# A change to a kernel

A Trainium2 kernel in raw Bass. Each change is traced through the code before it is run; then its result is given, and at the end why.

## The inputs

From the reference program:

~~~python
kernel_name = 'mk_macaron_d1_jaxref_r8_393d83'
_drawn_inputs = setup_inputs
def setup_inputs(seed: int=0):
    np.random.seed(seed)
    _w = jnp.asarray
    def _L0_attn_setup():
        import math
        import jax, jax.numpy as jnp
        import numpy as np
        BATCH, LENGTH, D_MODEL, D_STATE = (8, 256, 128, 64)
        DT_MIN, DT_MAX = (0.001, 0.1)
        key = jax.random.key(seed)
        k1, k2, k3, k4 = jax.random.split(key, 4)
        x = jax.random.normal(k1, (BATCH, LENGTH, D_MODEL), dtype=jnp.float32)
        log_dt = jax.random.uniform(k2, (D_MODEL,), dtype=jnp.float32) * (math.log(DT_MAX) - math.log(DT_MIN)) + math.log(DT_MIN)
        scale = 1.0 / math.sqrt(D_STATE)
        B = jax.random.normal(k3, (D_MODEL, D_STATE), dtype=jnp.float32) * scale
        C = jax.random.normal(k4, (D_MODEL, D_STATE), dtype=jnp.float32) * scale
        D = jnp.ones((D_MODEL,), dtype=jnp.float32)
        return {'x': x, 'log_dt': log_dt, 'B': B, 'C': C, 'D': D}
    _L0_attn_in = _L0_attn_setup()
    def _L0_ffn_setup():
        import jax, jax.numpy as jnp
        import numpy as np
        N_EMBD = 128
        N_EXPERTS = 8
        TOP_K = 2
        B, T = (4, 256)
        key = jax.random.key(seed)
        ks = jax.random.split(key, 8)
        C, E, H = (N_EMBD, N_EXPERTS, 4 * N_EMBD)
        s_in = 1.0 / np.sqrt(C)
        s_hid = 1.0 / np.sqrt(H)
        x = jax.random.normal(ks[0], (B, T, C), dtype=jnp.float32)
        W1 = jax.random.uniform(ks[1], (E, C, H), minval=-s_in, maxval=s_in, dtype=jnp.float32)
        b1 = jax.random.uniform(ks[2], (E, H), minval=-s_in, maxval=s_in, dtype=jnp.float32)
        W2 = jax.random.uniform(ks[3], (E, H, C), minval=-s_hid, maxval=s_hid, dtype=jnp.float32)
        b2 = jax.random.uniform(ks[4], (E, C), minval=-s_hid, maxval=s_hid, dtype=jnp.float32)
        Wg = jax.random.uniform(ks[5], (C, E), minval=-s_in, maxval=s_in, dtype=jnp.float32)
        bg = jax.random.uniform(ks[6], (E,), minval=-s_in, maxval=s_in, dtype=jnp.float32)
        return {'x': x, 'W1': W1, 'b1': b1, 'W2': W2, 'b2': b2, 'Wg': Wg, 'bg': bg}
    _L0_ffn_in = _L0_ffn_setup()
    _d = {'L0_attn_x': _L0_attn_in['x'], 'L0_attn_log_dt': _L0_attn_in['log_dt'], 'L0_attn_B': _L0_attn_in['B'], 'L0_attn_C': _L0_attn_in['C'], 'L0_attn_D': _L0_attn_in['D'], 'L0_ffn_W1': _L0_ffn_in['W1'], 'L0_ffn_b1': _L0_ffn_in['b1'], 'L0_ffn_W2': _L0_ffn_in['W2'], 'L0_ffn_b2': _L0_ffn_in['b2'], 'L0_ffn_Wg': _L0_ffn_in['Wg'], 'L0_ffn_bg': _L0_ffn_in['bg']}
    _x0 = _d['L0_attn_x']
    _d['L0_attn_x'] = jax.random.normal(jax.random.fold_in(jax.random.key(seed), 1), (16, 256, 128), dtype=_x0.dtype)
    del _x0
    return _d
def setup_inputs(seed=0):
    import zlib
    import numpy as np
    out = dict(_drawn_inputs(seed))
    spreads = {'L0_attn_D': (1.0, 0.2)}
    factors = {'L0_attn_log_dt': 64.0,
     'L0_attn_B': 64.0,
     'L0_attn_C': 64.0,
     'L0_ffn_b1': 5.063,
     'L0_ffn_b2': 4.234}
    for name, (base, spread) in spreads.items():
        noise = np.random.default_rng([zlib.crc32(name.encode()), seed]).standard_normal(out[name].shape)
        drawn = base * np.exp(spread * noise) if base else spread * noise
        out[name] = jnp.asarray(drawn.astype(out[name].dtype))
    for name, factor in factors.items():
        out[name] = (out[name] * factor).astype(out[name].dtype)
    return out
~~~

## The kernel

This version passes the check below. Parts that the changes do not touch are left out, as marked.

~~~python
import concourse.bass as bass
from concourse import mybir
from contextlib import ExitStack
P = 128
BATCH, LENGTH, D = 16, 256, 128
N_STATE = 64
E, HID, TOP_K = 8, 512, 2
HC = HID // P
NT = BATCH * LENGTH // P
G = 2
TG = NT // G
# ... lines 12 to 24 stand in the diff
KPAD = LENGTH + P
CB = 32
TC = 16
T_PARTS = D // TC
T_PLACES = T_PARTS - 1
def toeplitz_place(part, g):
    return part if part not in (0, T_PARTS - 1) else (0 if part else (0 if g == 0 else 2))
def conv_blocks(g):
    return [0, 1, 2, 3] if g == 0 else [1, 2, 3, 0]
def run_rounds(eng, base, blocks, straight=False):
    if straight:
        for r in range(ROUNDS):
            blocks(base + r * ROUND, r, r == 0, r == ROUNDS - 1)
        return
    blocks(base, 0, True, False)
    with eng.Fori(1, ROUNDS - 1) as r:
        blocks(r * ROUND + base, r, False, False)
    blocks(base + (ROUNDS - 1) * ROUND, ROUNDS - 1, False, True)
def block_steps(base, end):
    return [(u, base + u) for u in range(NB - (ROUNDS - 1) * ROUND if end else ROUND)]
NORMS = {("router", 0, 0): TG, ("router", 0, 1): TG, ("conv_a", 1, 1): TG // 2, ("conv_b", 1, 1): TG // 2,
         ("router", 1, 0): TG, ("router", 1, 1): TG}
HALVES = {"conv_a": range(TG // 2), "conv_b": range(TG // 2, TG), "router": range(TG)}
# ... lines 48 to 58 stand in the diff
    F32, F16, BF16, I32, U32 = mybir.dt.float32, mybir.dt.float16, mybir.dt.bfloat16, mybir.dt.int32, mybir.dt.uint32
    ALU, ACT, AX = mybir.AluOpType, mybir.ActivationFunctionType, mybir.AxisListType
    RMAX = bass.bass_isa.ReduceOp.max
    with ExitStack() as ctx:
        def sb(name, shape, dt=F32):
            return ctx.enter_context(nc.sbuf_tensor(name, shape, dt))
        def sem(name):
# ... lines 66 to 77 stand in the diff
        b1rows = sb("b1rows", [P, P], F16)
        b2rows = sb("b2rows", [P, D], BF16)
        sel = sb("sel", [P, E * HC], F16)
        sel3 = sb("sel3", [P, E], F16)
# ... lines 82 to 84 left out
        ident16 = sb("ident16", [P, P], F16)
        before16 = sb("before16", [P, P], F16)
        ones16 = sb("ones16", [P, P], F16)
        back16 = sb("back16", [P, P], F16)
# ... lines 89 to 100 stand in the diff
        xnt = between[:, 1536:1536 + 2 * P].rearrange("p (a c) -> p a c", a=2)
        TE = TG * E
        mv = sb("mv", [P, NT, 2])
# ... lines 104 to 106 left out
        xm = sb("xm", [P, 2, D])
# ... lines 108 to 110 left out
        oh = sb("oh", [P, TOP_K, TE], F16)
        ohk = [oh[:, k, :].rearrange("p (t e) -> p t e", e=E) for k in range(TOP_K)]
        chosen = sb("chosen", [P, TOP_K, TE])
        slotf = sb("slotf", [P, TOP_K, TG])
        ohs = sb("ohs", [P, TG, E], F16)
# ... lines 116 to 122 left out
        cnti = sb("cnti", [P, E], I32)
        ends = sb("ends", [P, E])
        slots = sb("slots", [P, LAYERS * G, TOP_K, TG], I32)
        prob = sb("prob", [P, LAYERS * G, TOP_K, TG])
        et1 = between[0:1, 1024:1024 + NB * E].rearrange("p (j e) -> p j e", e=E)
        et2 = sb("et2", [1, NB])
        etab = sb("etab", [1, LAYERS * G * NB], I32)
        prio = sb("prio", [P, E])
# ... lines 131 to 139 stand in the diff
            used[0] += n
            assert used[0] <= T_PLACES * TC * LENGTH
            return tview[:, used[0] - n:used[0]]
        w1st, w2st = scratch(E * HID), scratch(E * HID)
        w1chunk = lambda k: w1st.rearrange("p (e k q) -> p e k q", e=E, k=HC)[:, :, k, :]
        w2chunk = lambda k: w2st.rearrange("p (e k c) -> p e k c", e=E, k=HC)[:, :, k, :]
        w1part = lambda s, k: w1p[s][k].rearrange("p (e q) -> p e q", e=E)
# ... lines 147 to 153 stand in the diff
        kdiag = scratch(P)
        onesf = scratch(P)
        dcol = scratch(1)
        wparts = scratch(5)
        b1f, b2f = scratch(P), scratch(D)
        bank = [ctx.enter_context(nc.psum_tensor(f"bank{i}", [P, 512], F32)) for i in range(8)]
        HB, XB, YB = bank[0:4], bank[4:6], bank[6:8]
        CVB, CBK = HB, YB
        LG = XB[0]
        s_x = sems("s_x", 4)
        s_w1, s_w2, s_b1, s_b2, s_wg, s_s4 = (sem(n) for n in ("s_w1", "s_w2", "s_b1", "s_b2", "s_wg", "s_s4"))
        s_bzero = sem("s_bzero")
        s_zero = sem("s_zero")
        s_zfill = sem("s_zfill")
# ... lines 168 to 174 left out
        s_wready = sem("s_wready")
        s_kin = sem("s_kin")
# ... lines 177 to 183 stand in the diff
        s_kinv = sem("s_kinv")
        s_kinvc = sem("s_kinvc")
# ... lines 186 to 200 left out
        s_route = sem("s_route")
        s_scat = sems("s_scat", SC_SEMS)
        s_xs = sems("s_xs", XS_RING)
        s_xt = sem("s_xt")
        s_xtc = sem("s_xtc")
        s_h = sem("s_h")
        s_relu = sem("s_relu")
        s_hl = sem("s_hl")
# ... lines 209 to 216 stand in the diff
        s_revc = sem("s_revc")
        s_cv = sem("s_cv")
        s_cve = sem("s_cve")
        s_out = sem("s_out")
# ... lines 221 to 226 stand in the diff
            XQ = NT // 4
            sp.dma_start(xa[:, 0:XQ, :], x_t[:, 0:XQ, :]).then_inc(s_x[0], 16)
            sp.dma_start(xa[:, XQ:2 * XQ, :], x_t[:, XQ:2 * XQ, :]).then_inc(s_x[1], 16)
            sp.dma_start(wgs[:, :], wg).then_inc(s_wg, 16)
            sp.dma_start(bgs[:, :], bg.rearrange("(a e) -> a e", a=1).to_broadcast([P, E])).then_inc(s_wg, 16)
            sp.dma_start(xa[:, 2 * XQ:3 * XQ, :], x_t[:, 2 * XQ:3 * XQ, :]).then_inc(s_x[2], 16)
            sp.dma_start(xa[:, 3 * XQ:, :], x_t[:, 3 * XQ:, :]).then_inc(s_x[3], 16)
            sp.dma_start(w1st.rearrange("p (e h) -> p e h", e=E), w1.rearrange("e c h -> c e h")).then_inc(s_w1, 16)
            sp.dma_start(w2st.rearrange("p (j c) -> p j c", c=D),
                         w2.rearrange("e (k p) c -> p (e k) c", k=HC)).then_inc(s_w2, 16)
            def load_toeplitz(channel, count, place, signal):
# ... lines 238 to 264 stand in the diff
                        if toeplitz and start and u == ROUND - 1:
                            sp.wait_ge(s_kst, 16)
                            sp.wait_ge(s_kinvc, 1)
                        if toeplitz and not start and not end:
# ... lines 269 to 288 stand in the diff
            done = [0]
            def link(ins):
                done[0] += 1
# ... lines 292 to 297 stand in the diff
            nc.gpsimd.affine_select(out=ident[:, :], in_=ident[:, :], compare_op=ALU.not_equal, fill=1.0,
                                    base=0, pattern=[[-1, P]], channel_multiplier=1).then_inc(s_const, 1)
            link(nc.gpsimd.memset(ident16[:, :], 0.0))
            nc.gpsimd.affine_select(out=ident16[:, :], in_=ident16[:, :], compare_op=ALU.not_equal, fill=1.0,
                                    base=0, pattern=[[-1, P]], channel_multiplier=1).then_inc(s_const, 1)
# ... lines 303 to 308 stand in the diff
            link(nc.gpsimd.memset(before16[:, :], 1.0))
            nc.gpsimd.affine_select(out=before16[:, :], in_=before16[:, :], compare_op=ALU.is_gt, fill=0.0,
                                    base=0, pattern=[[1, P]], channel_multiplier=-1).then_inc(s_const, 1)
            link(nc.gpsimd.memset(segm[:, :, :], 1.0))
            nc.gpsimd.memset(segm[:, :, 0:1], 0.0).then_inc(s_const, 1)
            nc.gpsimd.iota(prio[:, :], pattern=[[-1, E]], base=E, channel_multiplier=0,
                           allow_small_or_imprecise_dtypes=True).then_inc(s_const, 1)
            nc.gpsimd.iota(tstart[:, :, :], pattern=[[BR, NB], [0, E]], base=0, channel_multiplier=0,
                           allow_small_or_imprecise_dtypes=True).then_inc(s_const, 1)
            nc.gpsimd.iota(nar, pattern=[[1, N_STATE]], base=1, channel_multiplier=0,
                           allow_small_or_imprecise_dtypes=True).then_inc(s_const, 1)
            nc.gpsimd.iota(kramp, pattern=[[1, LENGTH]], base=0, channel_multiplier=0,
# ... lines 321 to 323 left out
            link(nc.gpsimd.affine_select(out=sel[:, :], in_=sel[:, :], compare_op=ALU.not_equal, fill=1.0,
                                         base=0, pattern=[[-1, E * HC]], channel_multiplier=1))
            nc.gpsimd.affine_select(out=sel[:, :], in_=sel[:, :], compare_op=ALU.not_equal, fill=1.0,
                                    base=-32, pattern=[[-1, E * HC]], channel_multiplier=1).then_inc(s_const, 1)
            link(nc.gpsimd.memset(sel3[:, :], 0.0))
            for row in (0, 32, 64):
                ins = nc.gpsimd.affine_select(out=sel3[:, :], in_=sel3[:, :], compare_op=ALU.not_equal, fill=1.0,
                                              base=-row, pattern=[[-1, E]], channel_multiplier=1)
                if row < 64:
                    link(ins)
# ... lines 334 to 394 stand in the diff
            act.dma_start(sbt, s4_b).then_inc(s_s4, 16)
            act.dma_start(sct, s4_c).then_inc(s_s4, 16)
            act.dma_start(dcol, s4_d.rearrange("(d a) -> d a", a=1)).then_inc(s_s4, 16)
# ... lines 398 to 404 stand in the diff
            for row in (0, 32, 64):
                act.dma_start(b2f[row:row + E, :], b2).then_inc(s_b2, 16)
            LOWER, UPPER = range(TG // 2), range(TG // 2, TG)
            def normalise(kind, layer, g, tiles=None):
                def copy(m):
# ... lines 410 to 412 left out
                    nc.scalar.activation(xnt[:, m % 2, :], CBK[m % 2][:, 0:P], ACT.Copy).then_inc(s_xntc, 1)
                gate_tile = lg_of(layer, g) * TG
                tiles = HALVES[kind] if tiles is None else tiles
                for i in tiles:
                    n = norm_base(kind, layer, g) + i - HALVES[kind][0]
# ... lines 418 to 420 left out
                    if kind == "router" and i >= XN_RING:
                        act.wait_ge(s_xnt, gate_tile + i - XN_RING + 1)
                    nc.scalar.activation(xn[:, n % XN_RING, :], xa[:, g * TG + i, :], ACT.Identity,
                                         scale=rstd[:, i:i + 1], bias=nmr[:, i:i + 1]).then_inc(s_xn, 1)
                    if kind == "router" and i > tiles[0]:
                        copy(gate_tile + i - 1)
                if kind == "router":
                    copy(gate_tile + tiles[-1])
            def router_exps(layer, g):
                q = lg_of(layer, g)
# ... lines 431 to 433 left out
                nc.scalar.activation(m2[:, :], mt[:, :], ACT.Exp).then_inc(s_rexp, 1)
            def reversed_copies(g):
# ... lines 436 to 443 stand in the diff
                    nc.scalar.activation(w1part(0, k), w1chunk(k), ACT.Copy,
                                         scale=wsc[:, 2:3]).then_inc(s_wh, 1)
                for k in range(HC):
                    nc.scalar.activation(w2part(0, k), w2chunk(k), ACT.Copy,
                                         scale=wsc[:, 3:4]).then_inc(s_wh, 1)
            def kernel_power(n):
                nc.scalar.activation(kexp[:, bass.ds(n, 1), :].rearrange("p a l -> p (a l)"), kramp, ACT.Exp,
                                     scale=loga[:, bass.ds(n, 1)]).then_inc(s_kexp, 1)
            def experts(layer, g, kernel=False):
                base = lg_of(layer, g) * NB
                def copy_xt(n, v):
                    act.wait_ge(s_xt, n + 1)
                    if not first(n, 2):
                        act.wait_ge(s_h, 2 * n - 2)
                    nc.scalar.activation(xt[:, v % 2, :], XB[v % 2][:, 0:BR].bitcast(F16), ACT.Copy).then_inc(s_xtc, 1)
# ... lines 459 to 463 left out
                        nc.scalar.activation(hh[:, v % 2, j * 512:(j + 1) * 512], HB[2 * (v % 2) + j][:, :],
                                             ACT.Relu).then_inc(s_relu, 1)
# ... lines 466 to 472 stand in the diff
                copy_xt(base, base)
                def blocks(n0, r, start, end):
# ... lines 475 to 481 stand in the diff
                        if powers:
                            kernel_powers(u, 0)
                        relu(n0 + u, v)
                        if powers:
                            kernel_powers(u, 1)
                        if not start or u:
                            output(n0 + u - 1, v - 1)
                run_rounds(act, base, blocks)
                output(base + NB - 1, base + NB - 1)
# ... lines 491 to 493 left out
            act.wait_ge(s_kt, 1)
            nc.scalar.activation(th, dta, ACT.Tanh, scale=0.5).then_inc(s_ac, 1)
            router_exps(0, 0)
            normalise("router", 0, 1, LOWER)
# ... lines 498 to 500 left out
            act.wait_ge(s_kt, 2)
            experts(0, 0, kernel=True)
# ... lines 503 to 514 left out
        def _(dve):
            V = nc.vector
            done = [0]
            def link(ins):
                done[0] += 1
                ins.then_inc(s_chain, 1)
                dve.wait_ge(s_chain, done[0])
            def x_loaded(t):
                if t % (NT // 4) == 0:
                    dve.wait_ge(s_x[t // (NT // 4)], 16)
# ... lines 525 to 553 left out
            def split_tiles(kind, layer, g, tiles=None):
                tiles = HALVES[kind] if tiles is None else tiles
# ... lines 556 to 565 left out
            def route(layer, g, beside=()):
# ... lines 567 to 587 left out
                V.tensor_tensor(ohs[:, :, :], ohk[0], ohk[1], ALU.add).then_inc(s_oh, 1)
# ... lines 589 to 591 left out
                before = CBK[0][:, 0:TE].rearrange("p (t e) -> p t e", e=E)
# ... lines 593 to 603 left out
                dve.wait_ge(s_xl, norm_base("router", layer, g) + TG)
# ... lines 605 to 613 left out
                V.tensor_copy(slots[:, q, :, :], slotf[:, :, :]).then_inc(s_route, 1)
# ... lines 615 to 619 left out
            def weight_maxima(i):
                st, half = (w1st, w2st)[i // 2], E * HID // 2
# ... lines 622 to 630 left out
            def bias_rows():
# ... lines 632 to 637 left out
                V.tensor_tensor(wsc[:, 7:8], wsc[:, 2:3], wsc[:, 3:4], ALU.mult).then_inc(s_kin, 1)
# ... lines 639 to 643 left out
                link(V.tensor_scalar(b2f, b2f, wsc[:, 7:8], None, ALU.mult))
                for rows in (96, 64, 32):
                    if rows < 96:
                        link(V.tensor_tensor(b2f[0:rows, :], b2f[0:rows, :], b2rows[0:rows, :], ALU.subtract))
                    link(V.tensor_copy(b2rows[0:rows, :], b2f[0:rows, :]))
            def weights_low(part, chunk, scale, i, ks):
                for k in ks:
                    dve.wait_ge(s_wh, i * HC + k + 1)
                    V.scalar_tensor_tensor(part(1, k), chunk(k), scale, part(0, k),
                                           ALU.mult, ALU.subtract).then_inc(s_wready, 1)
            def kernel_rates():
                dve.wait_ge(s_const, 17)
                dve.wait_ge(s_ac, 1)
                V.tensor_scalar(dta, nar, dtt, -0.5, ALU.mult, ALU.mult).then_inc(s_kt, 1)
                dve.wait_ge(s_kt, 1)
            def kernel_arguments():
# ... lines 660 to 662 left out
                link(V.tensor_scalar(rden, th, -1.0, 1.0, ALU.mult, ALU.add))
                link(V.reciprocal(kw, rden))
                link(V.scalar_tensor_tensor(rden, th, -4.0, kw, ALU.mult, ALU.mult))
                link(V.tensor_tensor(rden, rden, rn, ALU.mult))
                link(V.tensor_tensor(rden, rden, sbt, ALU.mult))
# ... lines 668 to 682 stand in the diff
                link(V.tensor_scalar(kal.bitcast(I32), kmx.bitcast(I32), EXPONENT, EXPONENT, ALU.bitwise_and, ALU.bitwise_xor))
                link(V.tensor_scalar(kiv.bitcast(I32), kmx.bitcast(I32), EXPONENT, None, ALU.bitwise_and))
                link(V.tensor_scalar(kiv, kiv, 0.5, None, ALU.mult))
                V.tensor_scalar(kdiag, ident[:, :], kiv, None, ALU.mult).then_inc(s_kdiag, 1)
                link(V.tensor_scalar(kpad[:, P:, 0], kacc, kal, None, ALU.mult))
                V.scalar_tensor_tensor(kpad[:, P:, 1], kacc, kal, kpad[:, P:, 0], ALU.mult, ALU.subtract).then_inc(s_kpad, 1)
            def experts(layer, g, kernel=False, beside=None):
                base = lg_of(layer, g) * NB
                def split(n, v):
                    for j in range(2):
                        half = slice(j * 512, (j + 1) * 512)
                        dve.wait_ge(s_relu, 2 * n + j + 1)
                        V.scalar_tensor_tensor(hl[:, v % 2, half], HB[2 * (v % 2) + j][:, :], 0.0, hh[:, v % 2, half],
                                               ALU.max, ALU.subtract).then_inc(s_hl, 1)
                def output(n, v):
                    dve.wait_ge(s_ya, n + 1)
                    y = YB[v % 2][:, :].rearrange("p (a s c) -> p a s c", a=2, s=2)
# ... lines 700 to 712 stand in the diff
                output(base + NB - 1, base + NB - 1)
# ... lines 714 to 726 stand in the diff
                    combine(1, 0, [i - 1])
            BATCH_TILES = 4
            def first_conv_input(i):
                if i == 0:
                    dve.wait_ge(s_kinv, 1)
                    V.tensor_copy(kinv[:, :], CBK[1][:, 0:D]).then_inc(s_kinvc, 1)
                if 1 <= i <= TG:
                    combine(0, 0, [i - 1])
                b, step = divmod(i - 1 - BATCH_TILES, BATCH_TILES)
                if 0 <= b < TG // BATCH_TILES:
# ... lines 737 to 742 left out
                    if step >= 2:
# ... lines 744 to 748 left out
                        for i, c in enumerate(two):
                            ins = V.tensor_scalar(xm[:, i, :], xa[:, c, :], rstd[:, c:c + 1], nmr[:, c:c + 1],
# ... lines 751 to 756 left out
            def old_parts_scattered(groups):
                for k in range(SC_SEMS):
                    dve.wait_ge(s_scat[k], 16 * groups * (TG * TOP_K // SC_SEMS))
# ... lines 760 to 762 left out
            def conv_output(g, order):
                for i in order:
                    cb = conv_blocks(g)[i]
                    n = g * (D // CB) + i
                    dve.wait_ge(s_cv, n + 1)
                    tmp = cvt[:, n % 2, :].rearrange("p (t c) -> p t c", c=CB)
                    scale = kinv[:, cb * CB:(cb + 1) * CB].rearrange("p (a c) -> p a c", a=1).to_broadcast([P, TG, CB])
                    V.tensor_tensor(tmp, CVB[n % 4][:, :].rearrange("p (t c) -> p t c", c=CB), scale, ALU.mult).then_inc(s_cve, 1)
                    dve.wait_ge(s_cve, n + 1)
                    dst = xa[:, g * TG:(g + 1) * TG, cb * CB:(cb + 1) * CB]
                    link(V.tensor_tensor(dst, dst, tmp, ALU.add))
            ALL, LOWER, UPPER, BLOCKS = range(TG), range(TG // 2), range(TG // 2, TG), range(D // CB)
            statistics(0, LOWER, x_loaded)
            deviations(0, LOWER)
# ... lines 777 to 786 left out
            split_tiles("router", 0, 1, LOWER)
# ... lines 788 to 794 left out
            scale_prob(0, 2)
            experts(0, 0, kernel=True)
# ... lines 797 to 813 stand in the diff
            split_tiles("router", 1, 0)
            route(1, 0, beside=(lambda: conv_output(1, [0]), lambda: conv_output(1, [1])))
            conv_output(1, [2, 3])
            for cols in (LOWER, UPPER):
# ... lines 818 to 824 left out
            combine(1, 1, ALL)
        @block.tensor
        def _(pe):
            def mm(o, a, b, start, stop):
                return nc.tensor.matmul(o, lhsT=a, rhs=b, start=start, stop=stop)
            def logits(layer, g):
                q = lg_of(layer, g)
                def product(n):
                    t = n - q * TG
                    pe.wait_ge(s_xntc, n + 1)
                    mm(LG[:, t * E:(t + 1) * E], xnt[:, n % 2, :], wgs[:, :], True, True).then_inc(s_gate, 1)
                if q:
                    pe.wait_ge(s_route, q)
                if layer:
                    pe.wait_ge(s_revc, G * (TG // 2))
                for t in range(TG):
# ... lines 841 to 845 left out
                    nc.tensor.transpose(CBK[n % 2][:, 0:P], xn[:, m % XN_RING, :], ident[:, :]).then_inc(s_xnt, 1)
# ... lines 847 to 858 left out
            def experts(layer, g, prepare_output=None):
                base = lg_of(layer, g) * NB
                pe.wait_ge(s_route, (layer + 1) * G)
                def front(n, v):
                    pe.wait_ge(s_xs[v % XS_RING], (n - v % XS_RING) * (16 // XS_RING) + 16)
# ... lines 864 to 870 left out
                    last.then_inc(s_xt, 1)
                def hidden(n, v, e):
                    pe.wait_ge(s_xtc, n + 1)
                    xh, xl = xt[:, v % 2, 0:BR], xt[:, v % 2, BR:2 * BR]
                    for j in range(2):
# ... lines 876 to 878 left out
                        row = sel[:, bass.ds(e * HC + 2 * j, 2)].rearrange("p (k a) -> p k a", a=1).to_broadcast([P, 2, BR])
# ... lines 880 to 887 left out
                def output(n, v, e):
                    pe.wait_ge(s_hl, 2 * n + 2)
                    if not first(n, 2):
                        pe.wait_ge(s_yc, n - 1)
# ... lines 892 to 898 left out
                    row = b2rows[:, :].rearrange("p (a c) -> p a c", a=1).to_broadcast([P, 2, D])
                    mm(b[:, :, 0, :], sel3[:, bass.ds(e, 1)].to_broadcast([P, P]), row, False, True).then_inc(s_y, 1)
# ... lines 901 to 903 left out
                def blocks(n0, r, start, end):
# ... lines 905 to 907 left out
                    pe.load(er[0:len(steps)], etab[0:1, bass.ds(n0, len(steps))])
                    before = None if start else value(ep)
                    for u, v in steps:
                        if not (end and (u, v) == steps[-1]):
                            front(n0 + u + 1, v + 1)
                        e = value(er[u])
                        hidden(n0 + u, v, e)
                        if prepare_output and start and u == 1:
                            prepare_output()
                        if not start or u:
                            output(n0 + u - 1, v - 1, before)
                        before = e
                run_rounds(pe, base, blocks)
                output(base + NB - 1, base + NB - 1, value(er[len(block_steps(base, True)) - 1]))
            def reverse(g):
                pe.wait_ge(s_yc, G * NB)
                for i in range(TG // 2):
# ... lines 925 to 928 left out
                    else:
                        kind = "conv_a" if 2 * i < TG // 2 else "conv_b"
# ... lines 931 to 938 stand in the diff
                    cb = conv_blocks(g)[i]
                    n = g * (D // CB) + i
# ... lines 941 to 943 left out
                    for c in range(CB):
                        d = cb * CB + c
                        part = d // TC
                        if d == 0 and g == 0:
                            pe.wait_ge(s_toep, 16 * (ROUNDS - 2) * ROUND)
                        if d == D - TC and g == 0:
# ... lines 950 to 952 left out
                        at = toeplitz_place(part, g) * TC + d % TC
# ... lines 954 to 956 left out
                        xh, xl = xhl[:, a:z, 0, d], xhl[:, a:z, 1, d]
                        xh0, xl0 = xhl[:, a:z:2, 0, d], xhl[:, a:z:2, 1, d]
                        o, o1 = b[:, :, c], b[:, 1::2, c]
                        mm(o, th0, xh, True, False)
                        mm(o, th0, xl, False, False)
# ... lines 962 to 973 left out
            def kernel_scales():
                pe.wait_ge(s_kdiag, 1)
                pe.wait_ge(s_yc, NB)
                mm(CBK[1][:, 0:D], onesf, kdiag, True, True).then_inc(s_kinv, 1)
# ... lines 978 to 993 left out
def kernel(**inputs):
# ... lines 995 to 1008 left out
~~~

## The check

Each version is built for the chip and then run in the instruction-level simulator with its race detector on. The run must end, and the outputs must be finite and agree with the reference within bounds. A version can fail by a data race, a semaphore race, a deadlock, NaN or inf, wrong values, a read of memory that it has not written, or a refusal by the build. The simulator fills memory that was never written with NaN and refuses most reads of bytes that still belong to an earlier tile.

## Change 1, to the kernel above

~~~diff
--- before.py
+++ after.py
@@ -12,13 +12,14 @@
 BR = 2 * P
 ROUND = 4
 NB = (TG * P * TOP_K - E) // BR + E
+ROW = 2 * D + 2
+SPARE = 16
 ROUNDS = -(-NB // ROUND)
 STATES_PER_BLOCK = N_STATE // ((ROUNDS - 2) * ROUND)
 LAYERS = 2
 EPS = 1e-5
 LOG_FLOOR = -23.025850929940457
 XS_RING, YS_RING, XN_RING, YG_RING = 4, 2, 4, 4
-KSUM = 8
 TINY = 1e-15
 SC_SEMS = 8
 EXPONENT = 0x7F800000
@@ -48,11 +49,6 @@
 def norm_base(kind, layer, g):
     keys = list(NORMS)
     return sum(NORMS[k] for k in keys[:keys.index((kind, layer, g))])
-def gather_ring(q):
-    return 2 * YG_RING if q % G == G - 1 else YG_RING
-def gather_count(q, t):
-    r = t % gather_ring(q)
-    return t // gather_ring(q) + 1 + sum(TG // gather_ring(p) for p in range(q) if r < gather_ring(p))
 def first(n, count):
     return isinstance(n, int) and n < count
 def macaron_kernel(nc, x, log_dt, s4_b, s4_c, s4_d, w1, b1, w2, b2, wg, bg, out):
@@ -66,12 +62,14 @@
             return ctx.enter_context(nc.semaphore(name))
         def sems(name, n):
             return [sem(f"{name}{i}") for i in range(n)]
-        slot_x = [nc.dram_tensor(f"slot_x{g}", [NB * BR, 2 * D], F16, kind="Internal").ap() for g in range(G)]
-        slot_y = [[nc.dram_tensor(f"slot_y{l}{g}", [NB * BR, D], F32, kind="Internal").ap()
+        slot_x = [nc.dram_tensor(f"slot_x{g}", [NB * BR, ROW], F16, kind="Internal").ap() for g in range(G)]
+        pair_y = [[nc.dram_tensor(f"pair_y{l}{g}", [SPARE + TOP_K * TG * P, D], F32, kind="Internal").ap()
                    for g in range(G)] for l in range(LAYERS)]
         kern_d = nc.dram_tensor("kern_d", [P, 2 * KPAD], F16, kind="Internal").ap()
         xa = sb("xa", [P, NT, D])
-        xhl = sb("xhl", [P, NT, 2, D], F16)
+        xrow = sb("xrow", [P, NT, ROW], F16)
+        xparts = xrow[:, :, 0:2 * D]
+        xhl = xparts.rearrange("p t (s c) -> p t s c", s=2)
         w1p = [[sb(f"w1p{s}{k}", [P, E * P], F16) for k in range(HC)] for s in range(2)]
         w2p = [sb(f"w2p{k}", [P, E * 2 * D], F16) for k in range(HC)]
         toep = sb("toep", [P, T_PLACES * TC, 2 * LENGTH], F16)
@@ -89,12 +87,14 @@
         kinv = sb("kinv", [P, D])
         wsc = sb("wsc", [P, 8])
         wmax = sb("wmax", [P, 2])
-        xs = sb("xs", [P, XS_RING, 2, 2 * D], F16)
+        xs = sb("xs", [P, XS_RING, 2, ROW], F16)
         xt = sb("xt", [P, 2, 2 * BR], F16)
         hsplit = sb("hsplit", [P, 4, HC * BR], F16)
         hh, hl = hsplit[:, 0:2, :], hsplit[:, 2:4, :]
         ysb = sb("ysb", [P, YS_RING, 2, D])
         yg = sb("yg", [P, YG_RING, TOP_K, D])
+        ids = sb("ids", [P, TOP_K, TG], I32)
+        zid = sb("zid", [P, ROW - 2 * D], F16)
         between = hsplit[:, :, :].rearrange("p a b -> p (a b)").bitcast(F32)
         cvt = between[:, 0:1024].rearrange("p (a b) -> p a b", a=2)
         xn = between[:, 1024:1024 + XN_RING * D].rearrange("p (a c) -> p a c", a=XN_RING)
@@ -131,9 +131,7 @@
         segm = sb("segm", [P, E, TG], F16)
         one8 = sb("one8", [P, E])
         tstart = sb("tstart", [1, NB, E], F16)
-        ygs = [yg[:, r, :, :] for r in range(YG_RING)] + \
-              [xs[:, r, :, :].rearrange("p a c -> p (a c)").bitcast(F32).rearrange("p (k c) -> p k c", k=TOP_K) for r in range(XS_RING)]
-        zero16 = xt[:, 0, 0:2 * D]
+        zero16 = xt[:, 0, 0:ROW]
         tview = toep[:, :, :].rearrange("p a b -> p (a b)").bitcast(F32)
         used = [0]
         def scratch(n):
@@ -147,7 +145,7 @@
         w2part = lambda s, k: w2p[k].rearrange("p (e s c) -> p e s c", e=E, s=2)[:, :, s, :]
         kramp = scratch(LENGTH)
         kexp = scratch(N_STATE * LENGTH).rearrange("p (n l) -> p n l", n=N_STATE)
-        kacc, kaccp = scratch(LENGTH), scratch(LENGTH)
+        kacc = scratch(LENGTH)
         kpad = scratch(KPAD).bitcast(F16).rearrange("p (k s) -> p k s", s=2)
         nar, dta, loga, th, rden, rn, kw, sbt, sct = (scratch(N_STATE) for _ in range(9))
         ldt, dtt, kmx, kal, kiv = (scratch(1) for _ in range(5))
@@ -177,7 +175,6 @@
         s_kt = sem("s_kt")
         s_kexp = sem("s_kexp")
         s_kacc = sem("s_kacc")
-        s_kaccp = sem("s_kaccp")
         s_kpad = sem("s_kpad")
         s_kst = sem("s_kst")
         s_kdiag = sem("s_kdiag")
@@ -209,8 +206,8 @@
         s_y = sem("s_y")
         s_ya = sem("s_ya")
         s_yc = sem("s_yc")
-        s_yst = sems("s_yst", YS_RING)
-        s_yg = [sems(f"s_yg{k}", 2 * YG_RING) for k in range(TOP_K)]
+        s_yst = [sems(f"s_yst{a}", YS_RING) for a in range(2)]
+        s_yg = sems("s_yg", YG_RING)
         s_part = sem("s_part")
         s_comb = sem("s_comb")
         s_rev = sem("s_rev")
@@ -221,6 +218,17 @@
         x_t = x.rearrange("b (h p) c -> p (b h) c", p=P)
         out_t = out.rearrange("b (h p) c -> p (b h) c", p=P)
         lg_of = lambda layer, g: layer * G + g
+        def outputs_of_tile(eng, layer, g, t):
+            q = lg_of(layer, g)
+            if t == 0:
+                for a in range(2):
+                    for r in range(YS_RING):
+                        eng.wait_ge(s_yst[a][r], 16 * len([n for n in range((q + 1) * NB) if n % YS_RING == r]))
+            n = q * TG + t
+            if n >= YG_RING:
+                eng.wait_ge(s_comb, n - YG_RING + 1)
+            rows = pair_y[layer][g][SPARE:, :].rearrange("(k t p) c -> p t k c", k=TOP_K, p=P)[:, t, :, :]
+            eng.dma_start(yg[:, n % YG_RING, :, :], rows).then_inc(s_yg[n % YG_RING], 16)
         block = ctx.enter_context(nc.Block())
         @block.sync
         def _(sp):
@@ -238,27 +246,20 @@
                 src = bass.AP(kern_d.tensor, 2, [[2, P], [2 * KPAD, P], [1, 2 * LENGTH]])
                 sp.dma_start(toep[:, bass.ds(place, count), :], src[:, bass.ds(channel, count), :]).then_inc(signal, 16)
             TD = T_PLACES * TC // ((ROUNDS - 2) * ROUND)
-            STORE_LAG = ROUND
             def expert_io(layer, g, toeplitz=False):
                 base = lg_of(layer, g) * NB
                 for k in range(SC_SEMS):
                     sp.wait_ge(s_scat[k], 16 * (lg_of(layer, g) + 1) * (TG * TOP_K // SC_SEMS))
-                def rows_of(scratch, n, base=base):
-                    return scratch[bass.ds((n - base) * BR, BR), :].rearrange("(a p) c -> p a c", p=P)
                 def load(n, v):
                     if not first(n, XS_RING):
                         sp.wait_ge(s_xt, n - (XS_RING - 1))
-                    sp.dma_start(xs[:, v % XS_RING, :, :], rows_of(slot_x[g], n)).then_inc(s_xs[v % XS_RING], 16)
-                def store(n, v, g=g, base=base):
-                    sp.wait_ge(s_yc, n + 1)
-                    sp.dma_start(rows_of(slot_y[layer][g], n, base), ysb[:, v % YS_RING, :, :]).then_inc(s_yst[v % YS_RING], 16)
+                        for a in range(2):
+                            sp.wait_ge(s_yst[a][v % YS_RING], (n - v % YS_RING) * (16 // YS_RING) - (XS_RING // YS_RING - 1) * 16)
+                    rows = slot_x[g][bass.ds((n - base) * BR, BR), :].rearrange("(a p) c -> p a c", p=P)
+                    sp.dma_start(xs[:, v % XS_RING, :, :], rows).then_inc(s_xs[v % XS_RING], 16)
                 def blocks(n0, r, start, end):
                     for u, v in block_steps(base, end):
                         load(n0 + u, v)
-                        if not start:
-                            store(n0 + u - STORE_LAG, v)
-                        elif g:
-                            store(n0 + u - STORE_LAG, v, g - 1, base - NB)
                         if toeplitz and start and u == 2:
                             sp.wait_ge(s_kpad, 1)
                             sp.dma_start(kern_d, kpad.rearrange("p k s -> p (k s)")).then_inc(s_kst, 16)
@@ -269,20 +270,33 @@
                             c = (r - 1) * (ROUND * TD) + u * TD
                             load_toeplitz(c, TD, c, s_toep)
                 run_rounds(sp, base, blocks)
-                if g == G - 1:
-                    for n in range(base + NB - STORE_LAG, base + NB):
-                        store(n, n)
+            def load_outputs(layer, tiles):
+                for t in tiles:
+                    outputs_of_tile(sp, layer, G - 1, t)
             expert_io(0, 0)
             expert_io(0, 1, toeplitz=True)
+            sp.wait_ge(s_zero, 2)
+            sp.wait_ge(s_xt, G * NB)
+            for g in range(G):
+                sp.dma_start(slot_x[g].rearrange("(t p) c -> p t c", p=P)[:, :, 2 * D:],
+                             zid[:, :].rearrange("p (a c) -> p a c", a=1).to_broadcast([P, 2 * NB, ROW - 2 * D])).then_inc(s_zfill, 16)
+            load_outputs(0, range(TG // 2))
             sp.wait_ge(s_cv, 1)
             load_toeplitz(D - TC, TC, 0, s_tlast)
+            load_outputs(0, range(TG // 2, TG))
             sp.wait_ge(s_cv, D // CB + 1)
             load_toeplitz(0, TC, 2 * TC, s_tagain)
             for g in range(G):
                 expert_io(1, g)
-            for t in range(NT):
+            for t in range(TG):
                 sp.wait_ge(s_comb, NT + t + 1)
                 sp.dma_start(out_t[:, t, :], xa[:, t, :]).then_inc(s_out, 16)
+            for t in range(TG + 2):
+                if t < TG:
+                    load_outputs(1, [t])
+                if t >= 2:
+                    sp.wait_ge(s_comb, NT + TG + t - 1)
+                    sp.dma_start(out_t[:, TG + t - 2, :], xa[:, TG + t - 2, :]).then_inc(s_out, 16)
             sp.wait_ge(s_out, 16 * NT)
         @block.gpsimd
         def _(pool):
@@ -292,6 +306,7 @@
                 ins.then_inc(s_id, 1)
                 pool.wait_ge(s_id, done[0])
             nc.gpsimd.memset(zero16, 0.0).then_inc(s_zero, 1)
+            nc.gpsimd.memset(zid[:, :], 0.0).then_inc(s_zero, 1)
             nc.gpsimd.memset(b1f, 0.0).then_inc(s_bzero, 1)
             nc.gpsimd.memset(b2f, 0.0).then_inc(s_bzero, 1)
             link(nc.gpsimd.memset(ident[:, :], 0.0))
@@ -303,6 +318,7 @@
             link(nc.gpsimd.memset(back16[:, :], 0.0))
             nc.gpsimd.affine_select(out=back16[:, :], in_=back16[:, :], compare_op=ALU.not_equal, fill=1.0,
                                     base=1 - P, pattern=[[1, P]], channel_multiplier=1).then_inc(s_const, 1)
+            nc.gpsimd.iota(ids[:, :, :], pattern=[[TG * P, TOP_K], [P, TG]], base=SPARE, channel_multiplier=1).then_inc(s_zero, 1)
             nc.gpsimd.memset(ones16[:, :], 1.0).then_inc(s_const, 1)
             nc.gpsimd.memset(onesf, 1.0).then_inc(s_const, 1)
             nc.gpsimd.memset(one8[:, :], 1.0).then_inc(s_const, 1)
@@ -334,61 +350,50 @@
             ins.then_inc(s_const, 1)
             nc.gpsimd.memset(b1rows[:, :], 0.0).then_inc(s_const, 1)
             nc.gpsimd.memset(b2rows[:, :], 0.0).then_inc(s_const, 1)
-            def scatter(layer, g):
+            HALF = TG // 2
+            def scatter(layer, g, order):
                 q = lg_of(layer, g)
-                pool.wait_ge(s_route, q + 1)
-                for t in range(TG):
-                    if q == 0 and t == 2:
+                for i in order:
+                    k, t = divmod(i, TG)
+                    if i == 0:
+                        pool.wait_ge(s_route, q + 1)
+                        pool.wait_ge(s_zfill, 16 * G * (layer + 1))
+                    if i % HALF == 0:
+                        rows = xrow[:, g * TG + t:g * TG + t + HALF, 2 * D:].bitcast(I32)
+                        link(nc.gpsimd.tensor_copy(rows, ids[:, k, t:t + HALF].rearrange("p (t a) -> p t a", a=1)))
+                    if q == 0 and i == 4:
                         pool.wait_ge(s_wmax, 1)
                         nc.gpsimd.partition_all_reduce(wmax[:, :], wsc[:, 0:2], P, RMAX).then_inc(s_wall, 1)
-                    for k in range(TOP_K):
-                        i = t * TOP_K + k
-                        uses = q * (TG * TOP_K // SC_SEMS) + i // SC_SEMS
-                        if uses:
-                            pool.wait_ge(s_scat[i % SC_SEMS], 16 * uses)
-                        pool.indirect_dma_start(
-                            out=slot_x[g],
-                            out_offset=bass.IndirectOffsetOnAxis(ap=slots[:, q, k, t:t + 1].bitcast(U32), axis=0),
-                            in_=xhl[:, g * TG + t, :, :].rearrange("p s c -> p (s c)"), in_offset=None).then_inc(s_scat[i % SC_SEMS], 16)
-            def kernel_sum():
-                pool.wait_ge(s_kt, 2)
-                acc = kexp[:, N_STATE // 2:N_STATE // 2 + KSUM, :]
-                for n in range(N_STATE // 2, N_STATE, KSUM):
-                    pool.wait_ge(s_kexp, 2 * (n - N_STATE // 2 + KSUM))
-                    states = kexp[:, n:n + KSUM, :]
-                    weights = kw[:, n:n + KSUM].rearrange("p (n a) -> p n a", a=1).to_broadcast([P, KSUM, LENGTH])
-                    link(nc.gpsimd.tensor_tensor(states, states, weights, ALU.mult))
-                    if n > N_STATE // 2:
-                        link(nc.gpsimd.tensor_tensor(acc, acc, states, ALU.add))
-                half = KSUM // 2
-                while half > 1:
-                    link(nc.gpsimd.tensor_tensor(acc[:, 0:half, :], acc[:, 0:half, :], acc[:, half:2 * half, :], ALU.add))
-                    half //= 2
-                nc.gpsimd.tensor_tensor(kaccp, acc[:, 0, :], acc[:, 1, :], ALU.add).then_inc(s_kaccp, 1)
-            def gather(layer, g):
-                q = lg_of(layer, g)
-                for u in range(YS_RING):
-                    pool.wait_ge(s_yst[u], 16 * len([n for n in range((q + 1) * NB) if n % YS_RING == u]))
-                for t in range(TG):
-                    ring = gather_ring(q)
-                    before = q * TG + max(t - ring + 1, 0)
-                    if before:
-                        pool.wait_ge(s_comb, before)
-                    for k in range(TOP_K):
-                        pool.indirect_dma_start(
-                            out=ygs[t % ring][:, k, :], out_offset=None, in_=slot_y[layer][g],
-                            in_offset=bass.IndirectOffsetOnAxis(ap=slots[:, q, k, t:t + 1].bitcast(U32), axis=0),
-                        ).then_inc(s_yg[k][t % ring], 16)
-            pool.wait_ge(s_zfill, 16 * G)
-            scatter(0, 0)
-            scatter(0, 1)
-            kernel_sum()
-            gather(0, 0)
-            gather(0, 1)
-            scatter(1, 0)
-            scatter(1, 1)
-            gather(1, 0)
-            gather(1, 1)
+                    uses = q * (TG * TOP_K // SC_SEMS) + i // SC_SEMS
+                    if uses:
+                        pool.wait_ge(s_scat[i % SC_SEMS], 16 * uses)
+                    pool.indirect_dma_start(
+                        out=slot_x[g],
+                        out_offset=bass.IndirectOffsetOnAxis(ap=slots[:, q, k, t:t + 1].bitcast(U32), axis=0),
+                        in_=xrow[:, g * TG + t, :], in_offset=None).then_inc(s_scat[i % SC_SEMS], 16)
+            def scatter_outputs(layer, g, i):
+                n = lg_of(layer, g) * NB + i
+                pool.wait_ge(s_yc, n + 1)
+                for a in range(2):
+                    row = xs[:, n % XS_RING, a, 2 * D:].bitcast(U32)
+                    pool.indirect_dma_start(
+                        out=pair_y[layer][g], out_offset=bass.IndirectOffsetOnAxis(ap=row, axis=0),
+                        in_=ysb[:, n % YS_RING, a, :], in_offset=None).then_inc(s_yst[a][n % YS_RING], 16)
+            pool.wait_ge(s_zero, 3)
+            scatter(0, 0, range(TG * TOP_K))
+            for layer in range(LAYERS):
+                if layer:
+                    scatter(1, 0, range(TG * TOP_K))
+                done_dmas = 0
+                for i in range(NB):
+                    upto = min(TG * TOP_K, 8 + 3 * i // 2)
+                    scatter(layer, 1, range(done_dmas, upto))
+                    done_dmas = upto
+                    scatter_outputs(layer, 0, i)
+                for i in range(NB):
+                    if i < TG:
+                        outputs_of_tile(pool, layer, 0, i)
+                    scatter_outputs(layer, 1, i)
         @block.scalar
         def _(act):
             act.dma_start(ldt, log_dt.rearrange("(d a) -> d a", a=1)).then_inc(s_s4, 16)
@@ -398,7 +403,7 @@
             act.wait_ge(s_zero, 1)
             for g in range(G):
                 act.dma_start(slot_x[g].rearrange("(t p) c -> p t c", p=P),
-                              zero16.rearrange("p (a c) -> p a c", a=1).to_broadcast([P, 2 * NB, 2 * D])).then_inc(s_zfill, 16)
+                              zero16.rearrange("p (a c) -> p a c", a=1).to_broadcast([P, 2 * NB, ROW])).then_inc(s_zfill, 16)
             act.wait_ge(s_bzero, 2)
             for row in (0, 32):
                 act.dma_start(b1f[row:row + E * HC, :], b1.rearrange("e (k q) -> (e k) q", k=HC)).then_inc(s_b1, 16)
@@ -436,8 +441,8 @@
                 for i in range(TG // 2):
                     n = g * (TG // 2) + i
                     act.wait_ge(s_rev, n + 1)
-                    nc.scalar.activation(xhl[:, 2 * n:2 * n + 2, :, :].rearrange("p t s c -> p (t s c)"),
-                                         CBK[n % 2][:, :], ACT.Copy).then_inc(s_revc, 1)
+                    nc.scalar.activation(xparts[:, 2 * n:2 * n + 2, :],
+                                         CBK[n % 2][:, :].rearrange("p (t r) -> p t r", t=2), ACT.Copy).then_inc(s_revc, 1)
             def weights_high():
                 act.wait_ge(s_kin, 1)
                 for k in range(HC):
@@ -466,7 +471,8 @@
                 def output(n, v):
                     act.wait_ge(s_y, n + 1)
                     if not first(n, YS_RING):
-                        act.wait_ge(s_yst[v % YS_RING], (n - v % YS_RING) * (16 // YS_RING))
+                        for a in range(2):
+                            act.wait_ge(s_yst[a][v % YS_RING], (n - v % YS_RING) * (16 // YS_RING))
                     nc.scalar.activation(ysb[:, v % YS_RING, :, :],
                                          YB[v % 2][:, :].rearrange("p (a s c) -> p a s c", a=2, s=2)[:, :, 0, :],
                                          ACT.Copy).then_inc(s_ya, 1)
@@ -475,7 +481,7 @@
                     powers = kernel and not start and not end
                     def kernel_powers(u, part):
                         for i in range(STATES_PER_BLOCK // 2):
-                            kernel_power(((r - 1) * ROUND + u) * (STATES_PER_BLOCK // 2) + i + part * (N_STATE // 2))
+                            kernel_power(((r - 1) * ROUND + u) * STATES_PER_BLOCK + part * (STATES_PER_BLOCK // 2) + i)
                     for u, v in block_steps(base, end):
                         if not (end and (u, v) == block_steps(base, end)[-1]):
                             copy_xt(n0 + u + 1, v + 1)
@@ -668,15 +674,13 @@
                 V.tensor_tensor(kw, rden, sct, ALU.mult).then_inc(s_kt, 1)
                 V.memset(kacc, 0.0).then_inc(s_kacc, 1)
                 dve.wait_ge(s_kt, 2)
-            def kernel_sum(n, i):
-                dve.wait_ge(s_kexp, 2 * (n - i) + i + 1)
+            def kernel_sum(n):
+                dve.wait_ge(s_kexp, n + 1)
                 dve.wait_ge(s_kacc, n + 1)
                 V.scalar_tensor_tensor(kacc, kexp[:, bass.ds(n, 1), :].rearrange("p a l -> p (a l)"),
                                        kw[:, bass.ds(n, 1)], kacc, ALU.mult, ALU.add).then_inc(s_kacc, 1)
             def kernel_rows():
-                dve.wait_ge(s_kacc, N_STATE // 2 + 1)
-                dve.wait_ge(s_kaccp, 1)
-                link(V.tensor_tensor(kacc, kacc, kaccp, ALU.add))
+                dve.wait_ge(s_kacc, N_STATE + 1)
                 link(V.tensor_tensor(kacc[:, 0:1], kacc[:, 0:1], dcol, ALU.add))
                 link(V.tensor_reduce(kmx, kacc, AX.X, ALU.max, apply_absolute_value=True))
                 link(V.tensor_scalar(kmx, kmx, 1e-30, None, ALU.max))
@@ -700,13 +704,16 @@
                     place = ysb[:, v % YS_RING, :, :]
                     V.tensor_tensor(place, y[:, :, 1, :], place, ALU.add).then_inc(s_yc, 1)
                 def blocks(n0, r, start, end):
+                    def sums(u, part):
+                        if kernel and not start and not end:
+                            for i in range(STATES_PER_BLOCK // 2):
+                                kernel_sum(((r - 1) * ROUND + u) * STATES_PER_BLOCK + part * (STATES_PER_BLOCK // 2) + i)
                     for u, v in block_steps(base, end):
+                        sums(u, 0)
                         split(n0 + u, v)
                         if not start or u:
                             output(n0 + u - 1, v - 1)
-                        if kernel and not start and not end:
-                            for i in range(STATES_PER_BLOCK // 2):
-                                kernel_sum(((r - 1) * ROUND + u) * (STATES_PER_BLOCK // 2) + i, i)
+                        sums(u, 1)
                         if beside:
                             beside(r * ROUND + u)
                 run_rounds(dve, base, blocks, straight=beside is not None)
@@ -714,13 +721,12 @@
             def combine(layer, g, tiles):
                 q = lg_of(layer, g)
                 for t in tiles:
-                    n, r = q * TG + t, t % gather_ring(q)
+                    n, r = q * TG + t, t % YG_RING
                     tile = xa[:, g * TG + t, :]
-                    dve.wait_ge(s_yg[0][r], gather_count(q, t) * 16)
-                    V.scalar_tensor_tensor(tile, ygs[r][:, 0, :], prob[:, q, 0, t:t + 1], tile, ALU.mult, ALU.add).then_inc(s_part, 1)
-                    dve.wait_ge(s_yg[1][r], gather_count(q, t) * 16)
+                    dve.wait_ge(s_yg[r], (n // YG_RING + 1) * 16)
+                    V.scalar_tensor_tensor(tile, yg[:, r, 0, :], prob[:, q, 0, t:t + 1], tile, ALU.mult, ALU.add).then_inc(s_part, 1)
                     dve.wait_ge(s_part, n + 1)
-                    V.scalar_tensor_tensor(tile, ygs[r][:, 1, :], prob[:, q, 1, t:t + 1], tile, ALU.mult, ALU.add).then_inc(s_comb, 1)
+                    V.scalar_tensor_tensor(tile, yg[:, r, 1, :], prob[:, q, 1, t:t + 1], tile, ALU.mult, ALU.add).then_inc(s_comb, 1)
                 dve.wait_ge(s_comb, n + 1)
             def combine_beside(i):
                 if 1 <= i <= TG:
@@ -797,17 +803,17 @@
             kernel_rows()
             experts(0, 1, beside=first_conv_input)
             old_parts_scattered(G)
-            for b in range(3):
-                combine(0, 1, LOWER[3 * b:3 * b + 3])
-                conv_output(0, [b])
+            combine(0, 1, LOWER)
             statistics(1, LOWER)
             deviations(1, LOWER)
-            conv_output(0, [3])
+            conv_output(0, [0])
             split_tiles("conv_a", 1, 1)
             combine(0, 1, UPPER)
             statistics(1, UPPER)
             deviations(1, UPPER)
+            conv_output(0, [1, 2])
             split_tiles("conv_b", 1, 1)
+            conv_output(0, [3])
             for cols in (LOWER, UPPER):
                 statistics(0, cols)
                 deviations(0, cols)
@@ -931,8 +937,7 @@
                         pe.wait_ge(s_xl, norm_base(kind, 1, g) + 2 * i - HALVES[kind][0] + 2)
                     if n >= 2:
                         pe.wait_ge(s_revc, n - 1)
-                    mm(CBK[n % 2][:, :], back16[:, :], xhl[:, t:t + 2, :, :].rearrange("p t s c -> p (t s c)"),
-                       True, True).then_inc(s_rev, 1)
+                    mm(CBK[n % 2][:, :].rearrange("p (t r) -> p t r", t=2), back16[:, :], xparts[:, t:t + 2, :], True, True).then_inc(s_rev, 1)
                 pe.wait_ge(s_revc, (g + 1) * (TG // 2))
             def conv(g, order):
                 for i in order:
~~~

### Trace

1. Hunks in order.
   - Constants: ROW=258, SPARE=16, KSUM and the gather rings removed.
   - DRAM: `slot_x` rows widen to 258 f16; `slot_y` becomes `pair_y` [16+4096, 128].
   - SBUF: `xrow` holds `xhl` plus two id columns; `xs` widens; `ids` and `zid` are new; `ygs` and `kaccp` go.
   - Semaphores: `s_yst[a][r]`, four `s_yg`, no `s_kaccp`.
   - `outputs_of_tile` is new. SP loses its stores and gains an id re-zero and output loads.
   - Pool gains ids, `scatter` in order pieces, `scatter_outputs`; `kernel_sum` and `gather` go.
   - ACT: zero fill width, `reversed_copies`, `s_yst` waits, power order.
   - DVE: all 64 states summed, `combine` on `yg`, conv outputs reordered.
   - PE: `reverse` operand views.

2. Numbers: TG=16, NB=(4096-8)//256+8=23, ROUNDS=6, STATES_PER_BLOCK=4. The id is 2 f16 = 4 bytes at byte 512 of a 516-byte row; both are multiples of 4, so the I32 view is aligned. ids = 16+2048k+128t+p, at most 4111, the last row of `pair_y`. The copy is exact even through fp32.

3. Are ids overwritten while a scatter still reads them? At i=16 the copy rewrites tiles 0..7, read by DMAs i=0..7. Issues i=8..15 waited `s_scat[i % SC_SEMS]` for 16, so those have finished. At i=24, issues 16..23 waited for 32, covering 8..15. At q=2, i=0, the old readers are i=16..23 of q=0 (at i=8 they are i=24..31); q=1's first eight issues waited 16*4=64. For q=3 the q=2 issues waited 128. The `link` orders each copy before its DMA.

4. Zero fill. ACT waits `s_zero` 1 for `zero16`; the three increments come from Pool in program order, and Pool itself waits for 3. `s_zfill` gets 32 from ACT, then 32 from SP. SP's part follows `sp.wait_ge(s_xt, G * NB)` = 46, reachable only after Pool passed its 32, so that wait cannot be met by SP's increments. By 46, every layer-0 load has been consumed. Layer 1 scatters wait 64. Unfilled layer-1 rows then hold old finite x with id 0.

5. Does `xs` survive until `scatter_outputs` uses its ids? Load n=4 waits `(4-0)*8-16`=16, block 0's scatter, for both a. n=5: 16, block 1. n=23: 22*8-16=160, the ten odd blocks through 19. n=46: 352, the 22 even blocks through 42. Each is exactly block n-4. ACT's reuse of `ysb` at n=2 waits 16, block 0. Pool's `s_yc` wait n+1 follows the load through PE, ACT and DVE.

6. Progress of Pool in group 0. `upto` is 8, 9, 11, ... and 32 at i=16, so group 1's 32 scatters are issued before SP needs them in `expert_io(0, 1)`. Its wait `s_route` ≥ 2 is already needed by PE's `experts`. In layer 1, route 4 likewise precedes the experts. No cycle appears.

7. Progress in group 1. At i, Pool waits `s_comb` ≥ i-3 for tile i; DVE combines tile i-4 beside block i-3. That needs scatters of earlier blocks only, already issued. DVE beside block i needs tile i-1, issued before Pool's scatter i-1. The ring holds.

8. Group 1's outputs on SP. Tile 0 waits all 23 scatters per ring and half (368). n=23 waits `s_comb` 20, met inside `combine(0, 1, LOWER)`. SP then waits `s_cv` 1 and reloads place 0; DVE's `conv_output(0, [0])` needs the same count. UPPER loads follow, before `s_cv` 5. DVE takes blocks 1 and 2 after UPPER and block 3 after `conv_b`; conv(0) uses four HB banks, and in the old order all of it finished without `conv_a`. PE's final call order is left out, but this dependence is excluded by the printed old DVE order.

9. Final loop: load t=4 (n=52) waits `s_comb` 49; tile 0 was loaded at t=0. At t=17 SP waits 64, the last combine. `s_yg` on slot r expects `(n // YG_RING + 1) * 16`: n=16 gives 80, after four earlier fills. A refill follows the combine of n-4, so the Pool and SP increments are ordered.

10. Kernel sums: block 0 of round 1 makes states 0,1, then relu, then 2,3. DVE consumes 0,1 before the split and 2,3 after it. 16 blocks times 4 give `s_kacc` 65, which `kernel_rows` awaits. ACT issues the first pair before the relu DVE needs, so neither side stalls.

11. Are all read `pair_y` rows written? Each of the 4096 pairs owns one id, and reads begin at SPARE, so none is left unwritten. Padding rows have id 0. Do those writes race? Up to 23*256-4096=1792 padding rows per group go to row 0, repeated in one DMA and across unordered DMAs (a=0 and a=1). The Trainium skill warns that, on repeated scatter indices, only one writer's data lands. Row 0 is never read, so the value cannot matter. A detector resolving DRAM rows dynamically would still see write against write. The old scatters into one `slot_x` were also mutually unordered, so whole-tensor tracking cannot be in force; whether row-level tracking is remains open.

12. Operands: `reverse` and `reversed_copies` use [P,2,256] on both sides, 512 fp32 columns, one bank. Direct output loads have [P,2,128] on both sides. The PE lines that index `xs` in `front` are left out. SBUF growth is about 0.3 KiB; semaphores fall by 11.

13. Weighing: slot, id and semaphore arithmetic all close. The riskiest new access is the `scatter_outputs` write; real rows are disjoint by `ids`, and the shared row 0 lies below `pair_y[layer][g][SPARE:, :]`, never read. The forecast is a pass, with a reported data race on row 0 the main alternative.

Verdict before the run: it passes the check (chance of passing: 66 in 100).

### Result

The version failed with a data race.

~~~text
RaceCondition: Single-core race (core 0)
WRITE(pair_y00) without proper synchronization with prior op WRITE(pair_y00) that updates s_yst00 to 32, but this WRITE only waited on s_yst00 >= 16. Both are SDMA packets (numbered per (queue, engine) ring, over the whole run, in the order their producers registered them): prior is packets on SWDGE queue 0 (qPoolDynamic) engines 8,9,10,11,12,13,14,15 (#47 on engine 0); current is packets on SWDGE queue 0 (qPoolDynamic) engines 0,1,2,3,4,5,6,7,8,9,10,11,12,13,14,15 (#48 on engine 0): the two DMAs spray these bytes over their engines differently (or the simulator does not know which engine move [cut]
Prior Instruction I-963 :  PL DMACopy out=[dt.float32@pair_y00_set:[[128, 4112], [1, 128]]] in=[dt.float32@ysb_set:[[512, 128], [1, 128]], dt.uint32@xs_set+644:[[1032, 128], [1, 1]], R[Pool_last_index_961]] queue=qPoolDynamic mode=Copy oob_is_err=True cce_op=AluOpType.bypass single_packet=False ant_dge_precooked=False  update:S[s_yst00]+=16
Current Instruction I-966 :  PL DMACopy out=[dt.float32@pair_y00_set:[[128, 4112], [1, 128]]] in=[dt.float32@ysb_set+128:[[512, 128], [1, 128]], dt.uint32@xs_set+773:[[1032, 128], [1, 1]], R[Pool_last_index_964]] queue=qPoolDynamic mode=Copy oob_is_err=True cce_op=AluOpType.bypass single_packet=False ant_dge_precooked=False  update:S[s_yst10]+=16
~~~

## Trying a fix

Step 11 found this fault and left the tracking open. I-963 and I-966 are halves `a=0` and `a=1` of block 2: `xs` word offsets 644 and 773 are its two id columns. Both write row 0 of `pair_y00`. The wait for 16 on `s_yst00` covers only block 0.

~~~diff
--- before.py
+++ after.py
@@ -14,5 +14,5 @@
 NB = (TG * P * TOP_K - E) // BR + E
 ROW = 2 * D + 2
-SPARE = 16
+SPARE = NB * BR
 ROUNDS = -(-NB // ROUND)
 STATES_PER_BLOCK = N_STATE // ((ROUNDS - 2) * ROUND)
@@ -95,5 +95,5 @@
         yg = sb("yg", [P, YG_RING, TOP_K, D])
         ids = sb("ids", [P, TOP_K, TG], I32)
-        zid = sb("zid", [P, ROW - 2 * D], F16)
+        zid = sb("zid", [P, 2 * NB], I32)
         between = hsplit[:, :, :].rearrange("p a b -> p (a b)").bitcast(F32)
         cvt = between[:, 0:1024].rearrange("p (a b) -> p a b", a=2)
@@ -274,11 +274,15 @@
                 for t in tiles:
                     outputs_of_tile(sp, layer, G - 1, t)
+            def fill_ids():
+                for g in range(G):
+                    sp.dma_start(slot_x[g].rearrange("(t p) c -> p t c", p=P)[:, :, 2 * D:],
+                                 zid[:, :].bitcast(F16).rearrange("p (t c) -> p t c", c=ROW - 2 * D)).then_inc(s_zfill, 16)
+            sp.wait_ge(s_zero, 2)
+            sp.wait_ge(s_zfill, 16 * G)
+            fill_ids()
             expert_io(0, 0)
             expert_io(0, 1, toeplitz=True)
-            sp.wait_ge(s_zero, 2)
             sp.wait_ge(s_xt, G * NB)
-            for g in range(G):
-                sp.dma_start(slot_x[g].rearrange("(t p) c -> p t c", p=P)[:, :, 2 * D:],
-                             zid[:, :].rearrange("p (a c) -> p a c", a=1).to_broadcast([P, 2 * NB, ROW - 2 * D])).then_inc(s_zfill, 16)
+            fill_ids()
             load_outputs(0, range(TG // 2))
             sp.wait_ge(s_cv, 1)
@@ -307,5 +311,5 @@
                 pool.wait_ge(s_id, done[0])
             nc.gpsimd.memset(zero16, 0.0).then_inc(s_zero, 1)
-            nc.gpsimd.memset(zid[:, :], 0.0).then_inc(s_zero, 1)
+            nc.gpsimd.iota(zid[:, :], pattern=[[P, 2 * NB]], base=0, channel_multiplier=1).then_inc(s_zero, 1)
             nc.gpsimd.memset(b1f, 0.0).then_inc(s_bzero, 1)
             nc.gpsimd.memset(b2f, 0.0).then_inc(s_bzero, 1)
@@ -358,5 +362,5 @@
                     if i == 0:
                         pool.wait_ge(s_route, q + 1)
-                        pool.wait_ge(s_zfill, 16 * G * (layer + 1))
+                        pool.wait_ge(s_zfill, 16 * G * (layer + 2))
                     if i % HALF == 0:
                         rows = xrow[:, g * TG + t:g * TG + t + HALF, 2 * D:].bitcast(I32)
~~~

Slot row r now starts with id r, below `SPARE` = 5888, and real pairs hold ids 5888 to 9983. No two rows of a group's output scatters share a target, inside one DMA or between DMAs. `s_zfill` runs 32, 64, 96; SP waits for 32 before adding, and Pool waits for 64, then 96. The risks are about 180 more bytes of SBUF per partition, the I32 to F16 view, and a second fault in the parts that had not yet run. Chance of passing: 72 in 100.

The patched version stopped with an error in the simulator.

~~~text
RuntimeError: Attempt to update semaphore #170 s_yg0 but it's being used by a software dma
~~~

### A second try, on top of the first

The write race on `pair_y00` is gone: the run got past the output scatters of layer 0 group 0, and another fault that it hid now shows. `s_yg0` is slot 0 of the ring `s_yg`. `outputs_of_tile(pool, layer, 0, i)` adds to it by Pool's software DMAs for group 0, and `outputs_of_tile(sp, layer, G - 1, t)` adds to the same four semaphores by SP's hardware DMAs for group 1. The simulator refuses that mixture, however well the waits order the two. The old gathers came from Pool alone, so the change set this off. A repair gives each issuing engine its own semaphores: one ring per group. The waits in `combine` must then count one group's fills, `(layer * TG + t) // YG_RING + 1`. Of the other DMA semaphores printed, `s_yst` and `s_scat` are Pool's alone, and `s_zfill` belongs to ACT and SP, both hardware.

~~~diff
--- before.py
+++ after.py
@@ -208,5 +208,5 @@
         s_yc = sem("s_yc")
         s_yst = [sems(f"s_yst{a}", YS_RING) for a in range(2)]
-        s_yg = sems("s_yg", YG_RING)
+        s_yg = [sems(f"s_yg{g}", YG_RING) for g in range(G)]
         s_part = sem("s_part")
         s_comb = sem("s_comb")
@@ -229,5 +229,5 @@
                 eng.wait_ge(s_comb, n - YG_RING + 1)
             rows = pair_y[layer][g][SPARE:, :].rearrange("(k t p) c -> p t k c", k=TOP_K, p=P)[:, t, :, :]
-            eng.dma_start(yg[:, n % YG_RING, :, :], rows).then_inc(s_yg[n % YG_RING], 16)
+            eng.dma_start(yg[:, n % YG_RING, :, :], rows).then_inc(s_yg[g][n % YG_RING], 16)
         block = ctx.enter_context(nc.Block())
         @block.sync
@@ -728,5 +728,5 @@
                     n, r = q * TG + t, t % YG_RING
                     tile = xa[:, g * TG + t, :]
-                    dve.wait_ge(s_yg[r], (n // YG_RING + 1) * 16)
+                    dve.wait_ge(s_yg[g][r], ((layer * TG + t) // YG_RING + 1) * 16)
                     V.scalar_tensor_tensor(tile, yg[:, r, 0, :], prob[:, q, 0, t:t + 1], tile, ALU.mult, ALU.add).then_inc(s_part, 1)
                     dve.wait_ge(s_part, n + 1)
~~~

Each ring now has one issuer. A group fills a slot four times per layer, so layer 0 ends at 64 and tile 0 of layer 1 waits for 80, its fifth fill. Reuse of a `yg` slot between the groups is still ordered by `s_comb`, which counts across both. Four more semaphores stay below the eleven that the change freed. The remaining risk is a fault in the convolution or in layer 1, neither of which has been shown to finish. Chance of passing: 80 in 100.

The patched version passed the check.

The pass confirms both cures together: every scattered row has a target of its own, and each `s_yg` ring has one issuer. No hunk was tested alone, and the patched version was not run on a chip. SP's first `fill_ids()` waits for ACT's fill, so the two do not overlap, and Pool's first scatter waits for both. `SPARE` adds 5872 rows to each `pair_y` tensor. The change's direct output loads and scattered outputs remain.

## Why change 1 failed

Two rules decide the case, both from the messages. First, two DMAs that write the same bytes must be ordered, and no semaphore wait for the first stood between these two; here they were also sprayed over their engines differently, but one ring would not order the two writes either. The rule does not ask whether the bytes are read later. Before the change, blocks were stored to disjoint `slot_y` rows and pairs were scattered to distinct slots.

Second, a semaphore in use by a software DMA may not be updated by a DMA of the other kind. Pool issued every gather before the change, so every increment of `s_yg` was a software one.

On a chip, the shared row would not spoil the outputs: reads start at `pair_y[layer][g][SPARE:, :]`, and the Trainium skill says that a row repeated within one scatter DMA keeps one writer's data.

The trace in hindsight. Step 11 found the collision, "Padding rows have id 0", unordered "across unordered DMAs (a=0 and a=1)", and then set it aside: "Row 0 is never read, so the value cannot matter." That answers wrong values, not the check's question of two accesses that nothing orders. The same step had argued from the passing `slot_x` scatters that whole-tensor tracking could not be in force, which points to tracking by actual rows; it nevertheless called row-level tracking "open". Step 13 then let "never read" close the access.

Step 5 had also shown that the reuse waits cover only block n-2 or n-4, never the sibling half.

The second fault stood behind the first. Step 9 saw both issuers of `s_yg` and concluded that "the Pool and SP increments are ordered". That holds, but it answers only the order; the two kinds of DMA on one semaphore were not weighed.

The recounts of steps 2, 3, 5, 7 and 9 agree with the code.

To carry over. When a scatter sends padding to a shared dummy row, check that unordered scatters never name the same row; that the row is never read protects the values but not a race check on writes. When a change moves some DMAs to another engine, check also that no semaphore is then shared by software and hardware DMAs.
